# A change to a kernel

A Trainium2 kernel in raw Bass. Each change is traced through the code before it is run; then its result is given, and at the end why.

## The inputs

From the reference program:

~~~python
kernel_name = 'mk_gps_d1_gnn_r8_e88e23'
~~~

The reference program's inputs, by name, type and shape:

~~~text
x: float32 [6250, 256]
src: int32 [100000]
dst: int32 [100000]
L0_gnn_W1: float32 [256, 256]
L0_gnn_att_src1: float32 [4, 64]
L0_gnn_att_dst1: float32 [4, 64]
L0_gnn_b1: float32 [256]
L0_gnn_W2: float32 [256, 256]
L0_gnn_att_src2: float32 [4, 64]
L0_gnn_att_dst2: float32 [4, 64]
L0_gnn_b2: float32 [256]
L0_mix_Wqkv: float32 [1536, 256]
L0_mix_Wout: float32 [256, 512]
L0_mix_bout: float32 [256]
L0_ffn_gate_w: float32 [256, 16]
L0_ffn_gate_b: float32 [16]
L0_ffn_w1: float32 [16, 256, 512]
L0_ffn_b1: float32 [16, 512]
L0_ffn_w2: float32 [16, 512, 256]
L0_ffn_b2: float32 [16, 256]
L0_ffn_gamma: float32 [256]
L0_ffn_beta: float32 [256]
~~~

## The kernel

This version passes the check below. Parts that the changes do not touch are left out, as marked.

~~~python
from contextlib import ExitStack
import numpy as np
import concourse.bass as bass
from concourse import mybir
F32 = mybir.dt.float32
BF16 = mybir.dt.bfloat16
I32 = mybir.dt.int32
U32 = mybir.dt.uint32
ALU = mybir.AluOpType
ACT = mybir.ActivationFunctionType
AX = mybir.AxisListType
ds = bass.ds
P = 128
N = 6250
E = 100000
C = 256
H = 4
CH = C // H
NT = (N + P - 1) // P
LAST = N - (NT - 1) * P
KT = 8
CE = KT * P
SLOTS = 3
# ... lines 24 to 26 left out
GW = C + H
# ... lines 28 to 36 left out
NX = 16
FF = 512
A2 = 2 * N
XT = (A2 + NX * (P - 1)) // P
# ... lines 41 to 44 left out
class Chain:
    def __init__(self, eng, sem):
        self.eng, self.sem, self.base, self.n = eng, sem, 0, 0
    def link(self, ins):
        self.n += 1
        ins.then_inc(self.sem, 1)
        self.eng.wait_ge(self.sem, self.base + self.n)
    def hold(self, ins, tick):
        self.n += 1
        ins.then_inc(self.sem, 1)
        hold(self.eng, self.sem, self.base + self.n, tick)
    def at(self, base):
        self.base, self.n = base, 0
def rows_of(i):
    return LAST if isinstance(i, int) and i == NT - 1 else P
# ... lines 60 to 77 left out
BUFS = 4
def tiles(eng, *stages):
    def told(step):
        return lambda i, q, u: step(i, q)
    skewed(eng, NT, BUFS, BUFS, 1, [(o, told(step)) for o, step in stages])
def uses(q, n=NT):
    return len(range(q, n, BUFS))
def later(i, n):
    return not isinstance(i, int) or i >= n
def build(nc, a, out):
    dram = {}
    def scratch(name, shape, dt=F32):
        dram[name] = nc.dram_tensor(name, shape, dt, kind="Internal").ap()
        return dram[name]
# ... lines 92 to 98 stand in the diff
        def sb(name, shape, dt=F32, ctx=top):
            return ctx.enter_context(nc.sbuf_tensor(name, shape, dt))
        def stage(program, *args):
            own = []
            def sem(name):
                own.append(nc.alloc_semaphore(name=name))
                return own[-1]
            program(nc, *args, sem)
            nc.clear_and_free_semaphores(own)
            nc.all_engine_barrier()
        ident = sb("ident", [P, P])
# ... lines 110 to 120 stand in the diff
            identb = sb("identb", [P, P], BF16, gnn)
            iota = sb("iota", [P, P], BF16, gnn)
            mixM = sb("mixM", [P, 2, C], F32, gnn)
            dotsT = sb("dotsT", [P, 4, P], F32, gnn)
            wkvT = w1[:, 0:2]
            sq, ks = w1[:, 2], w1[:, 3, 0]
            vs = [w1[:, 11 + b, 0] for b in range(SLOTS)]
# ... lines 128 to 143 left out
            edges = (identb, iota, acc, own, peak, parts, windows)
            stage(prepare_edges, a, srcp, ident, identb, ones, iota, eps, code, lower, upper, first_tile, passes)
            stage(project_inputs, a, xnT_d, table[0], ident, eps, acc, dtab, dotsT, wkvT, wq, woutT)
            stage(bounds, 0, ident, ones, acc, dtab, own, peak, parts, wide)
            stage(maxima, 0, srcp, table[0], ident, identb, iota, own, peak, parts, wide, windows)
            stage(gat_edges, 0, srcp, table[0], *edges, attention)
            stage(project_hidden, a, table[1], ident, acc, dtab, w1, weights_in)
# ... lines 151 to 162 stand in the diff
    with ExitStack() as ctx:
        def sb(name, shape, dt=F32):
            return ctx.enter_context(nc.sbuf_tensor(name, shape, dt))
        iota_i = sb("iota_i", [P, P], I32)
        partition_i = sb("partition_i", [P, 1], I32)
        partition = sb("partition", [P, 1])
# ... lines 169 to 176 left out
        rows = sb("rows", [1, 2 * P])
# ... lines 178 to 186 left out
        s = {n: sem("e_" + n) for n in ("filled", "loaded", "stored", "consts", "steps", "turned", "rowed", "spread", "tiled", "zeroed")}
        block = ctx.enter_context(nc.Block())
# ... lines 189 to 191 left out
        def _(sp):
            sp.dma_start(srcp[0:E].rearrange("(p f) -> p f", p=P // 4), a["src"].rearrange("(p f) -> p f", p=P // 4)).then_inc(s["stored"], 16)
            sp.wait_ge(s["filled"], 3)
            sp.dma_start(srcp[E:NC * CE].rearrange("(p t) -> p t", t=KT), zero_i[0:P - REST, :]).then_inc(s["stored"], 16)
            sp.dma_start(dst_i[:, 0:FULL * KT].rearrange("p (k t) -> p k t", t=KT), whole).then_inc(s["loaded"], 16)
            sp.dma_start(dst_i[0:REST, FULL * KT:NC * KT], part).then_inc(s["loaded"], 16)
            sp.dma_start(by_chunk_i[0:FULL, :], a["dst"][0:FULL * CE].rearrange("(k e) -> k e", e=CE)).then_inc(s["loaded"], 16)
            sp.dma_start(by_chunk_i[FULL:NC, 0:REST * KT], a["dst"][FULL * CE:E].rearrange("(k e) -> k e", k=1)).then_inc(s["loaded"], 16)
            sp.wait_ge(s["stored"], 32)
        @block.gpsimd
        def _(pool):
            pool.memset(ones[:], 1.0)
            pool.memset(eps[:], EPS)
            pool.memset(ident[:], 0.0).then_inc(s["zeroed"], 1)
            pool.iota(iota_i[:], pattern=[[1, P]], base=0, channel_multiplier=0)
            pool.iota(partition_i[:], pattern=[[0, 1]], base=0, channel_multiplier=1)
            pool.wait_ge(s["zeroed"], 1)
            pool.affine_select(out=ident[:], in_=ident[:], compare_op=ALU.not_equal, fill=1.0, base=0,
                               pattern=[[-1, P]], channel_multiplier=1).then_inc(s["consts"], 1)
# ... lines 211 to 253 left out
        def _(pe):
            pe.wait_ge(s["consts"], 1)
            pe.wait_ge(s["tiled"], 1)
            pe.transpose(ps[0:1, 0:P], ends[:, 0:1], ident[:])
            pe.transpose(ps[0:1, P:2 * P], ends[:, 1:2], ident[:]).then_inc(s["turned"], 1)
            pe.wait_ge(s["rowed"], 1)
            pe.matmul(ps2[:, 0:2 * NC], ones[0:1, :], spread_row[:].rearrange("o a k -> o (a k)"), start=True, stop=True).then_inc(s["spread"], 1)
def project_inputs(nc, a, xnT_d, table, ident, eps, acc, dtab, dotsT, wkvT, wq, woutT, sem):
    with ExitStack() as ctx:
        def sb(name, shape, dt=F32):
            return ctx.enter_context(nc.sbuf_tensor(name, shape, dt))
        def pb(name, shape):
            return ctx.enter_context(nc.psum_tensor(name, shape, F32))
# ... lines 267 to 281 left out
        loaded, steps, turned, moved = sem("i_loaded"), sem("i_steps"), sem("i_turned"), sem("i_moved")
        first_block = ExitStack()
        block = first_block.enter_context(nc.Block())
        @block.sync
        def _(sp):
            sp.dma_start(wext[:, :, 0:C], a["L0_gnn_W1"].rearrange("(k p) n -> p k n", p=P)).then_inc(loaded, 16)
            sp.dma_start(att[:, 0, :], a["L0_gnn_att_src1"].rearrange("(o h) c -> o (h c)", o=1).to_broadcast([P, C])).then_inc(loaded, 16)
            sp.dma_start(att[:, 1, :], a["L0_gnn_att_dst1"].rearrange("(o h) c -> o (h c)", o=1).to_broadcast([P, C])).then_inc(loaded, 16)
            sp.dma_start(wkv[:], a["L0_mix_Wqkv"][MI:3 * MI, :].rearrange("(k p) c -> p k c", p=P)).then_inc(loaded, 16)
            sp.dma_start(wq, a["L0_mix_Wqkv"][0:MI, :].rearrange("(k p) c -> p k c", p=P)).then_inc(loaded, 16)
            sp.dma_start(wout[:], a["L0_mix_Wout"].rearrange("(k p) c -> p k c", p=P)).then_inc(loaded, 16)
# ... lines 293 to 331 left out
        def _(sp):
            def load(i, q):
                r = rows_of(i)
                if later(i, BUFS):
                    sp.wait_ge(s["xn"], i - BUFS + 1)
                sp.dma_start(x[0:r, q, :], a["x"][ds(i * P, r), :]).then_inc(s[f"x_in{q}"], 16)
            tiles(sp, (0, load))
        @block2.gpsimd
        def _(pool):
            def store_h(i, q):
                pool.wait_ge(s["h_out"], i * 2 + 2)
                pool.dma_start(table[ds(i * P, P), :], acc[:, ds(i, 1), :].rearrange("p o f -> p (o f)")).then_inc(s["h_stored"], 16)
            tiles(pool, (0, store_h))
            pool.wait_ge(s["h_stored"], 16 * NT)
# ... lines 346 to 362 left out
        def _(act):
# ... lines 364 to 370 left out
            def turned(i, q):
# ... lines 372 to 409 left out
def bounds(nc, layer, ident, ones, acc, dtab, own, peak, parts, wide, sem):
    with ExitStack() as ctx:
        def sb(name, shape, dt=F32):
            return ctx.enter_context(nc.sbuf_tensor(f"{name}_{layer}", shape, dt))
# ... lines 414 to 422 left out
        s = {n: sem(f"bd{layer}_{n}") for n in ("steps", "ends", "turned", "diagonal", "spread")}
        block = ctx.enter_context(nc.Block())
# ... lines 425 to 449 left out
        def _(pe):
            pe.wait_ge(s["ends"], 1)
            pe.transpose(ps[0:2 * H, 0:P], ends[:], ident[:]).then_inc(s["turned"], 1)
            pe.wait_ge(s["diagonal"], 1)
            pe.matmul(ps[:, 256:256 + 2 * H], ones[0:2 * H, :], diag[:], start=True, stop=True).then_inc(s["spread"], 1)
# ... lines 455 to 457 left out
def maxima(nc, layer, srcp, table, ident, identb, iota, own, peak, parts, wide, windows, sem):
    with ExitStack() as ctx:
        def sb(name, shape, dt=F32):
            return ctx.enter_context(nc.sbuf_tensor(f"{name}_{layer}", shape, dt))
        def pb(name, shape, dt=F32):
            return ctx.enter_context(nc.psum_tensor(f"{name}_{layer}", shape, dt))
# ... lines 464 to 470 left out
        hot = sb("mx_hot", [P, KT, P], BF16)
        hotT = sb("mx_hotT", [P, KT, P], BF16)
        away = sb("mx_away", [P, KT, P])
        target = sb("mx_target", [P, KT, H])
# ... lines 475 to 485 left out
        block = ctx.enter_context(nc.Block())
# ... lines 487 to 497 left out
        def _(sp):
            def step(g, c):
                sp.wait_ge(s["read"], g + 1)
                sp.dma_start(idx[:], srcp[ds(c * CE, CE)].rearrange("(p t) -> p t", t=KT)).then_inc(s["idx_in"], 16)
            with far(sp):
                passes_over(sp, lambda r: None, step)
        @block.gpsimd
        def _(pool):
            def step(g, c):
                hold(pool, s["idx_in"], g * 16 + 16, s["tick"])
                for k in range(KT):
                    pool.indirect_dma_start(out=G[:, k, :], out_offset=None, in_=table,
                                            in_offset=bass.IndirectOffsetOnAxis(ap=idx[:, k:k + 1], axis=0)).then_inc(s["g_in"], 16)
            with far(pool):
                passes_over(pool, lambda r: None, step)
# ... lines 513 to 520 left out
                    dve.tensor_scalar(hot[:, k, :], iota[:], code_r[:, ds(c * KT + k, 1)], None, ALU.is_equal).then_inc(s["hot"], 1)
# ... lines 522 to 561 left out
        def _(act):
            def step(g, c):
                act.wait_ge(s["turned"], g + 1)
                act.activation(hotT[:], psT[:], ACT.Copy).then_inc(s["hotT"], 1)
            with far(act):
                passes_over(act, lambda r: None, step)
# ... lines 568 to 586 left out
def gat_edges(nc, layer, srcp, table, identb, iota, acc, own, peak, parts, windows, attention, sem):
    with ExitStack() as ctx:
        def sb(name, shape, dt=F32):
            return ctx.enter_context(nc.sbuf_tensor(f"{name}_{layer}", shape, dt))
        def pb(name, shape, dt=F32):
            return ctx.enter_context(nc.psum_tensor(f"{name}_{layer}", shape, dt))
# ... lines 593 to 597 left out
        hot = sb("hot", [P, SLOTS, KT, P], BF16)
        hotf = sb("hotf", [P, SLOTS, KT, P])
        hotT = sb("hotT", [P, SLOTS, KT, P], BF16)
        both = sb("both_e", [P, 2 * KT, H])
# ... lines 602 to 607 left out
        if attention:
            xnT_d, eps, wkvT, wq, woutT, zmix, sq, ks, vs, xnT, dotsT, mixM = attention
# ... lines 610 to 616 left out
        block = ctx.enter_context(nc.Block())
        def chunks(eng, begin, end, *stages):
            rounds = eng.value_load(passes[0:1, 0:1], min_val=1, max_val=NT)
            with eng.Fori(0, rounds) as r:
                def told(step):
# ... lines 622 to 637 left out
        def _(sp):
            def load(g, c, q, par, use):
                sp.wait_ge(s["logits"], g + 1)
                sp.dma_start(idx[:, q, :], srcp[ds(c * CE, CE)].rearrange("(p t) -> p t", t=KT)).then_inc(s[f"idx_in{q}"], 16)
            def load_x(t, i, b, use):
                sp.wait_ge(s["values_ps"], t + 1)
                sp.wait_ge(s["keys_ps"], t + 1)
                sp.dma_start(xnT[b], xnT_d[ds(i, 1), :, :].rearrange("o p f -> (o p) f")).then_inc(s[f"xn_in{b}"], 16)
            chunks(sp, new_pass(sp), nothing, (0, load), (0, load_x, True))
        @block.gpsimd
        def _(pool):
            def gather(g, c, q, par, use):
                pool.wait_ge(s[f"idx_in{q}"], 16 * use + 16)
                hold(pool, s["added"], g + 1, s["tick"])
                for k in range(KT):
                    pool.indirect_dma_start(out=G[:, q, k, :], out_offset=None, in_=table,
                                            in_offset=bass.IndirectOffsetOnAxis(ap=idx[:, q, k:k + 1], axis=0)).then_inc(s[f"g_in{q}"], 16)
            chunks(pool, nothing, nothing, (0, gather))
        @block.vector
        def _(dve):
            dve.sem_inc(s["logits"], SLOTS)
            dve.sem_inc(s["target_read"], 1)
            dve.sem_inc(s["acc"], 4)
# ... lines 661 to 671 left out
            target, maximum = (both[:].rearrange("p (k g) h -> p k g h", g=2)[:, :, g, :] for g in range(2))
            def one_hot(g, c, q, par, use):
                for k in range(KT):
                    dve.tensor_scalar(hot[:, q, k, :], iota[:], code_r[:, ds(c * KT + k, 1)], None, ALU.is_equal).then_inc(s["hot"], 1)
# ... lines 676 to 690 left out
                dve.tensor_tensor(f, f, w, ALU.mult).then_inc(s["scaled"], 1)
            def gain(g, c, q, par, use):
                first = dve.value_load(window_tile[0:1, ds(c, 1)], min_val=0, max_val=NT)
                dve.wait_ge(s["added"], g + 1 + SLOTS)
                for half_of, mask in enumerate((lower, upper)):
                    dve.wait_ge(s["acc"], g * 2 + 4)
                    into = acc[:, ds(first + half_of, 1), :].rearrange("p o f -> p (o f)")
                    dve.scalar_tensor_tensor(into, psA[:, par, 0:GW], mask[:, ds(c, 1)], into, ALU.mult, ALU.add).then_inc(s["acc"], 1)
# ... lines 699 to 729 left out
        def _(act):
# ... lines 731 to 737 left out
            def turned(g, c, q, par, use):
# ... lines 739 to 814 left out
def project_hidden(nc, a, table, ident, acc, dtab, w1, weights_in, sem):
    with ExitStack() as ctx:
        def sb(name, shape, dt=F32):
            return ctx.enter_context(nc.sbuf_tensor(name, shape, dt))
# ... lines 819 to 828 left out
        block = ctx.enter_context(nc.Block())
# ... lines 830 to 842 left out
        def _(dve):
# ... lines 844 to 847 left out
            def scale(i, q):
                if later(i, 2):
                    dve.wait_ge(s["turned"], i - 1)
                dve.tensor_tensor(h[:, q % 2, :].rearrange("p (h c) -> p h c", h=H), acc[:, ds(i, 1), 0:C].rearrange("p o (h c) -> p (o h) c", h=H),
                                  rden[:, ds(i, 1), :].rearrange("p o (h c) -> p (o h) c", c=1).to_broadcast([P, H, CH]), ALU.mult).then_inc(s["hidden"], 1)
            tiles(dve, (0, scale))
        @block.scalar
        def _(act):
            act.wait_ge(s["loaded"], 80)
            for e in range(0, NX, 4):
                act.dma_start(w1[:, e:e + 4, :, :], a["L0_ffn_w1"][e:e + 4].rearrange("e (k p) f -> p e k f", p=P)).then_inc(weights_in, 16)
            def relu(i, q):
                act.wait_ge(s["turned"], i + 1)
                if later(i, 2):
                    act.wait_ge(s["projected"], i - 1)
                for kc in range(2):
                    act.activation(hT[:, q % 2, kc, :], psX[:, q % 2, kc * P:(kc + 1) * P], ACT.Relu, bias=bias[:, kc:kc + 1]).then_inc(s["relu"], 1)
            def copies(i, q):
                act.wait_ge(s["projected"], i + 1)
                act.activation(acc[:, ds(i, 1), :].rearrange("p o f -> p (o f)"), psH[:, q % 2, 0:GW], ACT.Copy).then_inc(s["out"], 1)
                act.activation(dtab[:, ds(i, 1), :].rearrange("p o f -> p (o f)"), psH[:, q % 2, GW:HW], ACT.Copy).then_inc(s["out"], 1)
            tiles(act, (0, relu), (1, copies))
        @block.tensor
        def _(pe):
            def turn(i, q):
                pe.wait_ge(s["hidden"], i + 1)
                if later(i, 2):
                    pe.wait_ge(s["relu"], i * 2 - 2)
                for kc in range(2):
                    ins = pe.transpose(psX[:, q % 2, kc * P:(kc + 1) * P], h[:, q % 2, kc * P:(kc + 1) * P], ident[:])
                ins.then_inc(s["turned"], 1)
            def project(i, q):
                pe.wait_ge(s["relu"], i * 2 + 2)
                if later(i, 2):
                    pe.wait_ge(s["out"], i * 2 - 2)
                for kc in range(2):
# ... lines 884 to 890 stand in the diff
        bias = sb("cbias", [P, 2, C])
        beta = sb("cbeta", [P, C])
        gate = sb("gate", [P, 2, NX])
        gbias = sb("gbias", [P, NX])
        x = sb("cx", [P, BUFS, C])
        xb = sb("cxb", [P, BUFS, C])
# ... lines 897 to 903 left out
        xf = sb("cxf", [P, BUFS, C])
# ... lines 905 to 908 left out
        number = sb("number", [P, NX])
        top = sb("top", [P, NT, 2])
        which = sb("which", [P, NT, 2])
        gap = sb("gap", [P, NT])
        one = sb("one", [P, NT])
# ... lines 914 to 916 left out
        s = {n: sem("c_" + n) for n in ("loaded", "steps", "x0", "x1", "x2", "x3", "mixed", "gat", "y", "yb",
                                        "divided", "halves", "inverse", "stats", "root", "xf", "xf_out0", "xf_out1", "xf_out2", "xf_out3", "turned", "xfT",
                                        "gated", "logits", "number", "bias", "xb", "gap", "exp", "tick")}
        block = ctx.enter_context(nc.Block())
        @block.sync
        def _(sp):
            sp.dma_start(bias[:, 0, :], a["L0_gnn_b2"].rearrange("(o c) -> o c", o=1).to_broadcast([P, C])).then_inc(s["loaded"], 16)
            sp.dma_start(bias[:, 1, :], a["L0_mix_bout"].rearrange("(o c) -> o c", o=1).to_broadcast([P, C])).then_inc(s["loaded"], 16)
            sp.dma_start(beta[:], a["L0_ffn_beta"].rearrange("(o c) -> o c", o=1).to_broadcast([P, C])).then_inc(s["loaded"], 16)
            sp.dma_start(gate[:], a["L0_ffn_gate_w"].rearrange("(k p) e -> p k e", p=P)).then_inc(s["loaded"], 16)
            sp.dma_start(gbias[:], a["L0_ffn_gate_b"].rearrange("(o e) -> o e", o=1).to_broadcast([P, NX])).then_inc(s["loaded"], 16)
            def load(i, q):
# ... lines 929 to 933 left out
                sp.dma_start(xnT[:, q, :, :].rearrange("p k f -> p (k f)"), xnT_d[ds(i, 1), :, :].rearrange("o p f -> (o p) f")).then_inc(s[f"x{q}"], 16)
# ... lines 935 to 976 left out
        def _(dve):
# ... lines 978 to 981 left out
            def divide(i, q):
                if later(i, BUFS):
                    dve.wait_ge(s["y"], i - BUFS + 1)
                dve.tensor_tensor(gat[:, q, :].rearrange("p (h c) -> p h c", h=H), acc[:, ds(i, 1), 0:C].rearrange("p o (h c) -> p (o h) c", h=H),
                                  rden[:, ds(i, 1), :].rearrange("p o (h c) -> p (o h) c", c=1).to_broadcast([P, H, CH]), ALU.mult).then_inc(s["divided"], 1)
# ... lines 987 to 990 left out
            def add_mix(i, q):
                dve.wait_ge(s["gat"], i + 1)
                dve.wait_ge(s["mixed"], i + 1)
                if later(i, BUFS):
                    dve.wait_ge(s["xf"], i - BUFS + 1)
# ... lines 996 to 1003 left out
            def invert(i, q):
                dve.wait_ge(s["root"], i + 1)
                dve.reciprocal(rs[:, q, 1:2], rs[:, q, 0:1]).then_inc(s["inverse"], 1)
            def normalise(i, q):
                dve.wait_ge(s["inverse"], i + 1)
                if later(i, BUFS):
                    dve.wait_ge(s["turned"], i - BUFS + 1)
                    dve.wait_ge(s[f"xf_out{q}"], (i - q) * 8)
                dve.tensor_scalar(xf[:, q, :], y[:, q, :], mv[:, q, 0:1], rs[:, q, 1:2], ALU.subtract, ALU.mult).then_inc(s["xf"], 1)
# ... lines 1013 to 1016 left out
            for k in range(2):
                l = masked if k else logits
                h = hot[:, :, k, :]
                chain.link(dve.tensor_reduce(top[:, :, k], l[:], AX.X, ALU.max))
                chain.link(dve.tensor_tensor(h, l[:], top[:, :, k:k + 1].to_broadcast([P, NT, NX]), ALU.not_equal))
                chain.link(dve.scalar_tensor_tensor(h, h, float(NX), wide, ALU.mult, ALU.add))
                chain.link(dve.tensor_reduce(which[:, :, k], h, AX.X, ALU.min))
                chain.link(dve.tensor_tensor(h, wide, which[:, :, k:k + 1].to_broadcast([P, NT, NX]), ALU.is_equal))
                if k == 0:
                    chain.link(dve.scalar_tensor_tensor(masked[:], h, -3e38, logits[:], ALU.mult, ALU.add))
# ... lines 1027 to 1034 stand in the diff
                act.wait_ge(s["stats"], i + 1)
                act.activation(rs[:, q, 0:1], mv[:, q, 1:2], ACT.Sqrt, bias=eps[:, 0:1]).then_inc(s["root"], 1)
            def turned(i, q):
                act.wait_ge(s["turned"], i + 1)
                if later(i, 2):
                    act.wait_ge(s["gated"], i - 1)
                act.activation(xfT[:, q % 2, :, :].rearrange("p k f -> p (k f)"), psT[:, q % 2, 0:2 * P], ACT.Copy).then_inc(s["xfT"], 1)
            def gates(i, q):
                act.wait_ge(s["gated"], i + 1)
# ... lines 1044 to 1078 stand in the diff
        part_i = sb("part_i", [P, NT, 2], I32)
        slot = sb("slot", [P, NT, 2])
# ... lines 1081 to 1095 stand in the diff
            for e in range(0, NX, 4):
# ... lines 1097 to 1102 stand in the diff
            pool.iota(across_i[:], pattern=[[1, P]], base=0, channel_multiplier=0).then_inc(s["consts"], 1)
            pool.iota(number_i[:], pattern=[[P, NT]], base=1, channel_multiplier=1).then_inc(s["consts"], 1)
# ... lines 1105 to 1126 stand in the diff
            dve.sem_inc(s["both"], 1)
            dve.memset(prev[:], 0.0)
            dve.wait_ge(s["ranked"], 1)
            for n, (lo, hi) in enumerate(parts):
                w = (hi - lo) * NX
                chain.link(dve.tensor_copy(rank[:, lo:hi, :].rearrange("p t e -> p (t e)"), ps[n][:, 0:w]))
                chain.link(dve.tensor_copy(total[:, :, lo:hi].rearrange("p e t -> p t e"), ps[2 + n][:, 0:w].rearrange("p (t e) -> p t e", e=NX)))
            chain.link(dve.tensor_tensor_scan(carry.rearrange("p e t -> p (e t)"), ones[:, 0:1].to_broadcast([P, NX * NT]),
                                              total.rearrange("p e t -> p (e t)"), 0.0, ALU.mult, ALU.add))
            chain.link(dve.tensor_copy(prev[:, 1:NX], carry[:, 0:NX - 1, NT - 1]))
            chain.link(dve.scalar_tensor_tensor(count[:], carry[:, :, NT - 1], float(P - 1), prev[:], ALU.add, ALU.subtract))
            chain.link(dve.tensor_tensor(carry, carry, total, ALU.subtract))
            chain.link(dve.tensor_copy(count_i[:], count[:]))
            chain.link(dve.tensor_scalar(count_i[:], count_i[:], 7, None, ALU.arith_shift_right))
# ... lines 1141 to 1146 stand in the diff
            chain.link(dve.tensor_tensor(rank, rank, first[:].rearrange("p (o e) -> p o e", o=1).to_broadcast([P, NT, NX]), ALU.add))
            for k in range(2):
                chain.link(dve.tensor_tensor(picked, rank, hot[:, :, k, :], ALU.mult))
                chain.link(dve.tensor_reduce(row[:, :, k], picked, AX.X, ALU.add))
# ... lines 1151 to 1177 stand in the diff
            pe.transpose(psB[:, 0:NX * FF // P], b1, ident[0:NX * FF // P, 0:NX * FF // P]).then_inc(s["b1T"], 1)
            pe.wait_ge(s["consts"], 3)
            pe.wait_ge(s["both"], 1)
            for n, (lo, hi) in enumerate(parts):
                w = (hi - lo) * NX
                rhs = both[:, lo:hi, :].rearrange("p t e -> p (t e)")
# ... lines 1184 to 1214 stand in the diff
                return lambda j, q, u: step(j, q)
            skewed(eng, XT, BUFS, BUFS, 0, [(n, told(step)) for n, step in stages])
        def expert_of(eng, j):
            return eng.value_load(expert[0:1, ds(j, 1)], min_val=0, max_val=NX - 1)
        @block.sync
        def _(sp):
            def bias(j, q):
                e = expert_of(sp, j)
                if later(j, 2):
                    sp.wait_ge(s["o"], j - 1)
                sp.dma_start(b2[:, q % 2, :], a["L0_ffn_b2"][ds(e, 1), :].to_broadcast([P, C])).then_inc(s[f"b2_{q % 2}"], 16)
            pairs(sp, (0, bias))
        @block.scalar
        def _(act):
            def turned(j, q):
                act.wait_ge(s["turned"], j + 1)
                if later(j, 2):
                    act.wait_ge(s["hid_ps"], j - 1)
                act.activation(xT[:, q % 2, :, :].rearrange("p k f -> p (k f)"), psX[:, q % 2, 0:2 * P], ACT.Copy).then_inc(s["xT"], 1)
            def weights(j, q):
                e = expert_of(act, j)
                if later(j, 2):
                    act.wait_ge(s["hid_ps"], j - 1)
                act.activation(w1e[:, q % 2, :, :].rearrange("p k f -> p (k f)"), w1[:, ds(e, 1), :, :].rearrange("p o k f -> p (o k f)"), ACT.Copy).then_inc(s["w1e"], 1)
            def scale(j, q):
                act.wait_ge(s["o"], j + 1)
                if later(j, 2):
                    act.wait_ge(s["summed"], (j - 1) * 16)
                act.activation(scaled[:, q % 2, :], o[:, q % 2, 0:C], ACT.Copy, scale=weight[:, ds(j, 1)]).then_inc(s["scaled"], 1)
            act.wait_ge(weights_in, 128)
# ... lines 1245 to 1250 stand in the diff
                if later(j, 2):
                    dve.wait_ge(s["o_ps"], j - 1)
                for k in range(FF // P):
                    dve.tensor_scalar(hidT[:, q % 2, k * P:(k + 1) * P], psH[:, q % 2, k * P:(k + 1) * P],
                                      b1T[:, ds(e, 1), k:k + 1].rearrange("p o k -> p (o k)"), 0.0, ALU.add, ALU.max).then_inc(s["hidT"], 1)
            def number(j, q):
                if later(j, BUFS):
                    hold(dve, s["turned"], j - BUFS + 1, s["tick"])
                dve.tensor_copy(source[:, q:q + 1], token[:, ds(j, 1)]).then_inc(s["source"], 1)
            def number_again(j, q):
                if later(j, 2):
                    hold(dve, s["summed"], (j - 1) * 16, s["tick"])
                dve.tensor_copy(target[:, q % 2:q % 2 + 1], token[:, ds(j, 1)]).then_inc(s["target"], 1)
            def result(j, q):
                dve.wait_ge(s["o_ps"], j + 1)
                dve.wait_ge(s[f"b2_{q % 2}"], (j - q % 2) * 8 + 16)
                if later(j, 2):
# ... lines 1268 to 1274 stand in the diff
                pe.wait_ge(s[f"x{q}"], (j - q) * 4 + 16)
                if later(j, 2):
                    pe.wait_ge(s["xT"], j - 1)
                for kc in range(2):
                    ins = pe.transpose(psX[:, q % 2, kc * P:(kc + 1) * P], x[:, q, kc * P:(kc + 1) * P], ident[:])
                ins.then_inc(s["turned"], 1)
            def up(j, q):
                pe.wait_ge(s["xT"], j + 1)
                pe.wait_ge(s["w1e"], j + 1)
                if later(j, 2):
                    pe.wait_ge(s["hidT"], (j - 1) * (FF // P))
# ... lines 1286 to 1288 left out
                ins.then_inc(s["hid_ps"], 1)
            def down(j, q):
                e = expert_of(pe, j)
                pe.wait_ge(s["hidT"], (j + 1) * (FF // P))
# ... lines 1293 to 1297 left out
                ins.then_inc(s["o_ps"], 1)
            pe.wait_ge(weights_in, 128)
            pairs(pe, (0, turn), (3, down), (1, up))
        @block.gpsimd
        def _(pool):
            def gather(j, q):
                hold(pool, s["source"], j + 1, s["tick"])
                pool.indirect_dma_start(out=x[:, q, :], out_offset=None, in_=xf_d,
                                        in_offset=bass.IndirectOffsetOnAxis(ap=source[:, q:q + 1], axis=0)).then_inc(s[f"x{q}"], 16)
            def add(j, q):
                pool.wait_ge(s["scaled"], j + 1)
                if later(j, 1):
                    pool.wait_ge(s["summed"], j * 16)
# ... lines 1311 to 1317 stand in the diff
        def sb(name, shape, dt=F32):
            return ctx.enter_context(nc.sbuf_tensor(name, shape, dt))
        DEEP = 8
        gamma = sb("gamma", [P, C])
        moe = sb("fmoe", [P, DEEP, C])
        unit = sb("funit", [P, BUFS, C])
# ... lines 1324 to 1327 left out
        s = {n: sem("f_" + n) for n in ("loaded", "halves", "inverse", "scaled", "stats", "root", "scale", "unit", "o", "tick")}
        s.update({f"{n}{q}": sem(f"f_{n}{q}") for n in ("moe", "out") for q in range(DEEP)})
        block = ctx.enter_context(nc.Block())
        def told(step):
# ... lines 1332 to 1335 left out
        def _(sp):
            sp.dma_start(gamma[:], a["L0_ffn_gamma"].rearrange("(o e) -> o e", o=1).to_broadcast([P, C])).then_inc(s["loaded"], 16)
            def load(i, q):
                if later(i, DEEP):
                    sp.wait_ge(s["unit"], i - DEEP + 1)
                sp.dma_start(moe[:, q, :], moe_d[ds(i * P, P), :]).then_inc(s[f"moe{q}"], 16)
            deep(sp, (0, load))
        @block.gpsimd
        def _(pool):
            def store(i, q):
                r = rows_of(i)
                pool.wait_ge(s["o"], i + 1)
                pool.dma_start(out[ds(i * P, r), :], o[0:r, q, :]).then_inc(s[f"out{q}"], 16)
            deep(pool, (0, store))
            for q in range(DEEP):
                pool.wait_ge(s[f"out{q}"], 16 * len(range(q, NT, DEEP)))
        @block.scalar
        def _(act):
            def root(i, q):
                act.wait_ge(s["stats"], i + 1)
                act.activation(rs[:, q % BUFS, 0:1], mv[:, q % BUFS, 1:2], ACT.Sqrt, bias=eps[:, 0:1]).then_inc(s["root"], 1)
            def unit_rows(i, q):
                act.wait_ge(s["scale"], i + 1)
                if later(i, BUFS):
                    act.wait_ge(s["scaled"], i - BUFS + 1)
                act.activation(unit[:, q % BUFS, :], moe[:, q, :], ACT.Identity, bias=rs[:, q % BUFS, 2:3], scale=rs[:, q % BUFS, 1:2]).then_inc(s["unit"], 1)
            deep(act, (3, unit_rows), (1, root))
# ... lines 1363 to 1377 left out
                dve.scalar_tensor_tensor(rs[:, q % BUFS, 2:3], mv[:, q % BUFS, 0:1], -1.0, rs[:, q % BUFS, 1:2], ALU.mult, ALU.mult).then_inc(s["scale"], 1)
# ... lines 1379 to 1382 left out
                dve.tensor_tensor(o[:, q, :], unit[:, q % BUFS, :], gamma[:], ALU.mult).then_inc(s["scaled"], 1)
# ... lines 1384 to 1391 left out
def kernel(**inputs):
# ... lines 1393 to 1398 left out
    for name in _INS:
        array = _np.ascontiguousarray(inputs[name])
        arrays[f"in_{name}"] = array
        args[name] = nc.dram_tensor(f"in_{name}", array.shape, _mybir.dt.from_np(array.dtype), kind="ExternalInput").ap()
# ... lines 1403 to 1406 left out
~~~

## The check

Each version is built for the chip and then run in the instruction-level simulator with its race detector on. The run must end, and the outputs must be finite and agree with the reference within bounds. A version can fail by a data race, a semaphore race, a deadlock, NaN or inf, wrong values, a read of memory that it has not written, or a refusal by the build. The simulator fills memory that was never written with NaN and refuses most reads of bytes that still belong to an earlier tile.

## Change 1, to the kernel above

~~~diff
--- before.py
+++ after.py
@@ -92,7 +92,7 @@
     srcp = scratch("srcp", (NC * CE,), I32)
     xnT_d = scratch("xnT_d", (NT, P, C))
     table = [scratch("table0", (NT * P, GW)), scratch("table1", (NT * P, GW))]
-    xf_d = scratch("xf_d", ((NT + 1) * P, C))
+    xf_d = scratch("xf_d", ((NT + 1) * P, GW))
     moe_d = scratch("moe_d", ((NT + 1) * P, C))
     weights_in = nc.alloc_semaphore(name="weights_in")
     with ExitStack() as top:
@@ -110,11 +110,11 @@
         ones = sb("ones", [P, P])
         eps = sb("eps", [P, 1])
         token = sb("slot_token", [P, XT], I32)
-        weight = sb("slot_weight", [P, XT])
+        expert_f = sb("expert_f", [P, XT])
         expert = sb("expert", [1, XT], I32)
+        extra = sb("extra", [P, NT + 1, 4])
         w1e = sb("w1e", [P, 2, 2, FF])
         hot = w1e[:].rearrange("p a k f -> p (a k f)")[:, 0:NT * 2 * NX].rearrange("p (t k e) -> p t k e", k=2, e=NX)
-        share = sb("share", [P, NT, 2])
         w1 = sb("w1", [P, NX, 2, FF])
         acc = sb("acc", [P, NT + 2, GW])
         with ExitStack() as gnn:
@@ -151,12 +151,12 @@
             stage(bounds, 1, ident, ones, acc, dtab, own, peak, parts, wide)
             stage(maxima, 1, srcp, table[1], ident, identb, iota, own, peak, parts, wide, windows)
             stage(gat_edges, 1, srcp, table[1], *edges, None)
-            stage(combine, a, xnT_d, xf_d, moe_d, ident, eps, acc, mixM, hot, share)
+            stage(combine, a, xnT_d, xf_d, moe_d, ident, eps, acc, mixM, hot, extra)
         with ExitStack() as ffn:
             w2 = sb("w2", [P, NX, FF // P, C], F32, ffn)
             b1T = sb("b1T", [P, NX, FF // P], F32, ffn)
-            stage(order, a, ident, ones, hot, share, token, weight, expert, w1e, w2, b1T, weights_in)
-            stage(experts, a, xf_d, moe_d, ident, expert, token, weight, w1, w1e, w2, b1T, acc, weights_in)
+            stage(order, a, xf_d, ident, ones, hot, extra, token, expert_f, expert, w1e, w2, b1T, weights_in)
+            stage(experts, a, xf_d, moe_d, ident, expert, expert_f, token, w1, w1e, w2, b1T, acc, weights_in)
         stage(finish, a, moe_d, out, eps, acc)
     nc.clear_and_free_semaphores([weights_in])
 def prepare_edges(nc, a, srcp, ident, identb, ones, iota, eps, code, lower, upper, first_tile, passes, sem):
@@ -884,7 +884,7 @@
                     ins = pe.matmul(psH[:, q % 2, 0:HW], hT[:, q % 2, kc, :], wext[:, kc, :], start=(kc == 0), stop=(kc == 1))
                 ins.then_inc(s["projected"], 1)
             tiles(pe, (0, turn), (1, project))
-def combine(nc, a, xnT_d, xf_d, moe_d, ident, eps, acc, mixM, hot, share, sem):
+def combine(nc, a, xnT_d, xf_d, moe_d, ident, eps, acc, mixM, hot, extra, sem):
     with ExitStack() as ctx:
         def sb(name, shape, dt=F32):
             return ctx.enter_context(nc.sbuf_tensor(name, shape, dt))
@@ -1027,8 +1027,12 @@
             dve.tensor_tensor(gap[:], top[:, :, 1], top[:, :, 0], ALU.subtract).then_inc(s["gap"], 1)
             dve.wait_ge(s["exp"], 1)
             chain.link(dve.tensor_scalar(one[:], gap[:], 1.0, None, ALU.add))
-            chain.link(dve.reciprocal(share[:, :, 0], one[:]))
-            chain.link(dve.tensor_tensor(share[:, :, 1], share[:, :, 0], gap[:], ALU.mult))
+            chain.link(dve.reciprocal(one[:], one[:]))
+            chain.link(dve.tensor_tensor(extra[:, 0:NT, 0], one[:], gap[:], ALU.mult))
+            dve.tensor_tensor(extra[:, 0:NT, 1], one[:], extra[:, 0:NT, 0], ALU.subtract)
+            dve.tensor_copy(extra[:, 0:NT, 2], which[:, :, 0])
+            dve.memset(extra[:, 0:NT, 3], 0.0)
+            dve.memset(extra[:, NT, :], 0.0)
         @block.scalar
         def _(act):
             def root(i, q):
@@ -1044,35 +1048,38 @@
                 act.activation(logits[:, ds(i, 1), :].rearrange("p o f -> p (o f)"), psG[:, q % 2, 0:NX], ACT.Copy).then_inc(s["logits"], 1)
             def store(i, q):
                 act.wait_ge(s["xf"], i + 1)
-                act.dma_start(xf_d[ds(i * P, P), :], xf[:, q, :]).then_inc(s[f"xf_out{q}"], 16)
+                act.dma_start(xf_d[ds(i * P, P), 0:C], xf[:, q, :]).then_inc(s[f"xf_out{q}"], 16)
                 act.dma_start(moe_d[ds(i * P, P), :], xf[:, q, :]).then_inc(s[f"xf_out{q}"], 16)
             tiles(act, (7, gates), (3, root), (6, turned), (6, store))
             for rows in (xf_d, moe_d):
-                act.dma_start(rows[NT * P:(NT + 1) * P, :], xf[:, (NT - 1) % BUFS, :]).then_inc(s[f"xf_out{(NT - 1) % BUFS}"], 16)
+                act.dma_start(rows[NT * P:(NT + 1) * P, 0:C], xf[:, (NT - 1) % BUFS, :]).then_inc(s[f"xf_out{(NT - 1) % BUFS}"], 16)
             act.wait_ge(s["gap"], 1)
             act.activation(gap[:], gap[:], ACT.Exp).then_inc(s["exp"], 1)
             for q in range(BUFS):
                 act.wait_ge(s[f"xf_out{q}"], 32 * uses(q) + (32 if q == (NT - 1) % BUFS else 0))
-def order(nc, a, ident, ones, hot, share, token, weight, expert, w1e, w2, b1T, weights_in, sem):
+def order(nc, a, xf_d, ident, ones, hot, extra, token, expert_f, expert, w1e, w2, b1T, weights_in, sem):
     with ExitStack() as ctx:
         def sb(name, shape, dt=F32):
             return ctx.enter_context(nc.sbuf_tensor(name, shape, dt))
+        GROUP = 3
+        groups = [range(g, min(g + GROUP, NT)) for g in range(0, NT, GROUP)]
         rest = w1e[:].rearrange("p a k f -> p (a k f)")[:, NT * 2 * NX:]
         b1, across, before, number = rest[0:NX * FF // P, 0:P], rest[:, P:2 * P], rest[:, 2 * P:3 * P], rest[:, 3 * P:3 * P + NT]
-        work = sb("order_work", [P, 4 * NT * NX + 128])
+        work = sb("order_work", [P, 4 * NT * NX])
         size = NT * NX
         rank, both = (work[:, o:o + size].rearrange("p (t e) -> p t e", e=NX) for o in (0, 3 * size))
         total, carry = (work[:, o:o + size].rearrange("p (e t) -> p e t", t=NT) for o in (size, 2 * size))
         picked = both
-        at_slot = work[:, 0:4 * P].rearrange("p (b k f) -> p b k f", b=2, k=2)
-        at_tile = work[:, 4 * P:4 * P + 8 * XT].rearrange("p (b k a f) -> p b k a f", b=2, k=2, a=2)
-        past = work[0:1, 4 * P + 8 * XT:4 * P + (8 + NX) * XT].rearrange("o (t e) -> o t e", e=NX)
+        slots = work[:, 0:4 * GROUP * P].rearrange("p (b m f) -> p b m f", b=2, f=P)
+        places = work[:, 4 * GROUP * P:4 * GROUP * (P + XT)].rearrange("p (b m f) -> p b m f", b=2, f=XT)
         none, found = work[:, 0:XT], work[:, XT:2 * XT]
         prev = sb("xprev", [P, NX])
         count = sb("xcount", [P, NX])
         count_i = sb("xcount_i", [P, NX], I32)
         ntiles = sb("ntiles", [P, NX])
         upto = sb("upto", [P, NX])
+        upto_e = sb("upto_e", [NX, 1])
+        past = sb("past", [NX, XT])
         first = sb("xfirst", [P, NX])
         row = sb("row", [P, NT, 2])
         row_i = sb("row_i", [P, NT, 2], I32)
@@ -1081,15 +1088,20 @@
         tile = sb("tile", [P, NT, 2])
         number_i = sb("onumber_i", [P, NT], I32)
         across_i = sb("across_i", [P, P], I32)
-        owner = sb("owner", [1, XT])
         spare = sb("ospare", [P, 1])
         ps = [ctx.enter_context(nc.psum_tensor(f"ops{n}", [P, 512], F32)) for n in range(4)]
         psL = ctx.enter_context(nc.psum_tensor("opsL", [P, 512], F32))
         psB = ctx.enter_context(nc.psum_tensor("opsB", [P, 512], F32))
-        s = {n: sem("o_" + n) for n in ("consts", "steps", "both", "ranked", "pads", "rows", "tokens", "shares", "listed", "b1", "b1T")}
+        psE = ctx.enter_context(nc.psum_tensor("opsE", [P, 512], F32))
+        s = {n: sem("o_" + n) for n in ("consts", "steps", "both", "ranked", "pads", "slots", "places", "tokens", "listed", "b1", "b1T", "extra",
+                                        "upto", "column", "past", "owner")}
         block = ctx.enter_context(nc.Block())
         HALF = (NT + 1) // 2
         parts = ((0, HALF), (HALF, NT))
+        @block.sync
+        def _(sp):
+            sp.dma_start(xf_d.rearrange("(t p) c -> p t c", p=P)[:, :, C:GW], extra[:]).then_inc(s["extra"], 16)
+            sp.wait_ge(s["extra"], 16)
         @block.scalar
         def _(act):
             act.dma_start(b1, a["L0_ffn_b1"].rearrange("e (k p) -> (e k) p", p=P)).then_inc(s["b1"], 16)
@@ -1097,6 +1109,11 @@
                 act.dma_start(w2[:, e:e + 4, :, :], a["L0_ffn_w2"][e:e + 4].rearrange("e (k p) f -> p e k f", p=P)).then_inc(weights_in, 16)
             act.wait_ge(s["b1T"], 1)
             act.activation(b1T[:].rearrange("p e k -> p (e k)"), psB[:, 0:NX * FF // P], ACT.Copy)
+            for g, group in enumerate(groups):
+                act.wait_ge(s["places"], g + 1)
+                for m, i in enumerate(group):
+                    pair = places[:, g % 2, 2 * m:2 * m + 2, :]
+                    act.activation(pair, pair, ACT.Copy, scale=number[:, i:i + 1]).then_inc(s["tokens"], 1)
         @block.gpsimd
         def _(pool):
             pool.memset(before, 1.0).then_inc(s["pads"], 1)
@@ -1105,22 +1122,13 @@
             pool.wait_ge(s["pads"], 1)
             pool.affine_select(out=before, in_=before, compare_op=ALU.is_gt, fill=0.0, base=0,
                                pattern=[[1, P]], channel_multiplier=-1).then_inc(s["consts"], 1)
-            pool.wait_ge(s["rows"], 1)
-            def shares(i, q):
-                if later(i, 2):
-                    pool.wait_ge(s["listed"], i - 1)
-                for k in range(2):
-                    pool.tensor_scalar(at_tile[:, q % 2, k, 1, :], across[:, 0:XT], tile[:, ds(i, 1), k:k + 1].rearrange("p o f -> p (o f)"),
-                                       share[:, ds(i, 1), k:k + 1].rearrange("p o f -> p (o f)"), ALU.is_equal, ALU.mult).then_inc(s["shares"], 1)
-            for i in range(NT):
-                shares(i, i % BUFS)
         @block.vector
         def _(dve):
             chain = Chain(dve, s["steps"])
             dve.wait_ge(s["consts"], 3)
             chain.link(dve.tensor_copy(number, number_i[:]))
             dve.tensor_scalar(spare[:], number[:, 0:1], float(N), None, ALU.add)
-            chain.link(dve.tensor_copy(across[:], across_i[:]))
+            chain.link(dve.tensor_copy(across, across_i[:]))
             end = hot[:, NT - 1, :, :].rearrange("p s e -> p (s e)")
             chain.link(dve.tensor_scalar(end, end, before[:, LAST:LAST + 1], None, ALU.mult))
             chain.link(dve.tensor_tensor(both, hot[:, :, 0, :], hot[:, :, 1, :], ALU.add))
@@ -1141,6 +1149,7 @@
             chain.link(dve.tensor_copy(ntiles[:], count_i[:]))
             chain.link(dve.memset(first[:], 1.0))
             chain.link(dve.tensor_tensor_scan(upto[:], first[:], ntiles[:], 0.0, ALU.mult, ALU.add))
+            dve.sem_inc(s["upto"], 1)
             chain.link(dve.tensor_tensor(first[:], upto[:], ntiles[:], ALU.subtract))
             chain.link(dve.scalar_tensor_tensor(first[:], first[:], float(P), prev[:], ALU.mult, ALU.subtract))
             chain.link(dve.tensor_tensor(rank, rank, carry.rearrange("p e t -> p t e"), ALU.add))
@@ -1151,27 +1160,26 @@
             chain.link(dve.tensor_copy(row_i[:], row[:]))
             chain.link(dve.tensor_scalar(part_i[:], row_i[:], 7, None, ALU.arith_shift_right))
             chain.link(dve.tensor_copy(tile[:], part_i[:]))
-            dve.sem_inc(s["rows"], 1)
             chain.link(dve.tensor_scalar(part_i[:], row_i[:], P - 1, None, ALU.bitwise_and))
             chain.link(dve.tensor_copy(slot[:], part_i[:]))
-            def tokens(i, q):
-                if later(i, 2):
-                    dve.wait_ge(s["listed"], i - 1)
-                for k in range(2):
-                    dve.tensor_scalar(at_slot[:, q % 2, k, :], across[:], slot[:, ds(i, 1), k:k + 1].rearrange("p o f -> p (o f)"), None, ALU.is_equal)
-                    dve.tensor_scalar(at_tile[:, q % 2, k, 0, :], across[:, 0:XT], tile[:, ds(i, 1), k:k + 1].rearrange("p o f -> p (o f)"),
-                                      number[:, ds(i, 1)], ALU.is_equal, ALU.mult).then_inc(s["tokens"], 1)
-            tiles(dve, (0, tokens))
-            chain.link(dve.tensor_tensor(past, across[0:1, 0:XT].rearrange("o (t e) -> o t e", e=1).to_broadcast([1, XT, NX]),
-                                         upto[0:1, :].rearrange("o (t e) -> o t e", t=1).to_broadcast([1, XT, NX]), ALU.is_ge))
-            chain.link(dve.tensor_reduce(owner[:], past, AX.X, ALU.add))
-            chain.link(dve.tensor_scalar(owner[:], owner[:], float(NX - 1), None, ALU.min))
-            dve.tensor_copy(expert[:], owner[:])
+            for g, group in enumerate(groups):
+                n, lo, hi = 2 * len(group), group[0], group[-1] + 1
+                if g >= 2:
+                    dve.wait_ge(s["listed"], groups[g - 2][-1] + 1)
+                for into, width, at, told in ((places, XT, tile, "places"), (slots, P, slot, "slots")):
+                    dve.tensor_tensor(into[:, g % 2, 0:n, :], across[:, 0:width].rearrange("p (m f) -> p m f", m=1).to_broadcast([P, n, width]),
+                                      at[:, lo:hi, :].rearrange("p t (k f) -> p (t k) f", f=1).to_broadcast([P, n, width]), ALU.is_equal).then_inc(s[told], 1)
+                if g == 2:
+                    dve.wait_ge(s["column"], 1)
+                    chain.link(dve.tensor_copy(upto_e[:], psE[0:NX, 0:1]))
+                    dve.tensor_scalar(past[:], across[0:NX, 0:XT], upto_e[:, 0:1], None, ALU.is_ge).then_inc(s["past"], 1)
+            dve.wait_ge(s["owner"], 1)
+            chain.link(dve.tensor_scalar(expert_f[:], psE[:, P:P + XT], float(NX - 1), None, ALU.min))
+            dve.tensor_copy(expert[:], expert_f[0:1, :])
             dve.wait_ge(s["listed"], NT)
             chain.link(dve.tensor_scalar(none, psL[:, 0:XT], 0.0, spare[:, 0:1], ALU.is_equal, ALU.mult))
             chain.link(dve.scalar_tensor_tensor(found, psL[:, 0:XT], -1.0, none, ALU.add, ALU.add))
             dve.tensor_copy(token[:], found)
-            dve.tensor_copy(weight[:], psL[:, XT:2 * XT])
         @block.tensor
         def _(pe):
             pe.wait_ge(s["b1"], 16)
@@ -1184,31 +1192,37 @@
                 pe.matmul(ps[n][:, 0:w], before, rhs, start=True, stop=True)
                 ins = pe.matmul(ps[2 + n][:, 0:w], ones[:], rhs, start=True, stop=True)
             ins.then_inc(s["ranked"], 1)
-            def lists(i, q):
-                r = rows_of(i)
-                pe.wait_ge(s["tokens"], i * 2 + 2)
-                pe.wait_ge(s["shares"], i * 2 + 2)
-                for k in range(2):
-                    ins = pe.matmul(psL[:, 0:2 * XT], at_slot[0:r, q % 2, k, :], at_tile[0:r, q % 2, k, :, :].rearrange("p a f -> p (a f)"),
-                                    start=(not later(i, 1) and k == 0), stop=(r == LAST and k == 1), skip_group_check=True)
-                ins.then_inc(s["listed"], 1)
-            tiles(pe, (0, lists))
-def experts(nc, a, xf_d, moe_d, ident, expert, token, weight, w1, w1e, w2, b1T, acc, weights_in, sem):
+            pe.wait_ge(s["upto"], 1)
+            pe.transpose(psE[0:NX, 0:P], upto[:], ident[:]).then_inc(s["column"], 1)
+            for g, group in enumerate(groups):
+                pe.wait_ge(s["slots"], g + 1)
+                for m, i in enumerate(group):
+                    r = rows_of(i)
+                    pe.wait_ge(s["tokens"], i + 1)
+                    for k in range(2):
+                        ins = pe.matmul(psL[:, 0:XT], slots[0:r, g % 2, 2 * m + k, :], places[0:r, g % 2, 2 * m + k, :],
+                                        start=(i == 0 and k == 0), stop=(i == NT - 1 and k == 1), skip_group_check=True)
+                    ins.then_inc(s["listed"], 1)
+                if g == 3:
+                    pe.wait_ge(s["past"], 1)
+                    pe.matmul(psE[:, P:P + XT], ones[0:NX, :], past[:], start=True, stop=True).then_inc(s["owner"], 1)
+def experts(nc, a, xf_d, moe_d, ident, expert, expert_f, token, w1, w1e, w2, b1T, acc, weights_in, sem):
     with ExitStack() as ctx:
         def sb(name, shape, dt=F32):
             return ctx.enter_context(nc.sbuf_tensor(name, shape, dt))
         def pb(name):
             return ctx.enter_context(nc.psum_tensor(name, [P, 2, 512], F32))
-        x = sb("xx", [P, BUFS, C])
+        x = sb("xx", [P, BUFS, GW])
         xT = sb("xxT", [P, 2, 2, P])
         hidT = sb("hidT", [P, 2, FF])
         b2 = sb("xb2", [P, 2, C])
         scaled = sb("xscaled", [P, 2, C])
+        weight = sb("xweight", [P, XT])
         source = sb("xsource", [P, BUFS], I32)
         target = sb("xtarget", [P, 2], I32)
         o = acc[:, NT:NT + 2, :]
         psX, psH, psO = pb("xpsX"), pb("xpsH"), pb("xpsO")
-        s = {n: sem("x_" + n) for n in ("x0", "x1", "x2", "x3", "turned", "xT", "w1e", "hid_ps", "hidT", "o_ps", "o", "b2_0", "b2_1", "scaled", "summed", "source", "target", "tick")}
+        s = {n: sem("x_" + n) for n in ("x0", "x1", "x2", "x3", "turned", "xT", "w1e", "hid_ps", "hidT", "o_ps", "o", "b2_0", "b2_1", "scaled", "summed", "source", "target", "share", "tick")}
         block = ctx.enter_context(nc.Block())
         def pairs(eng, *stages):
             def told(step):
@@ -1245,6 +1259,12 @@
             pairs(act, (0, weights), (0, turned), (3, scale))
         @block.vector
         def _(dve):
+            share = Chain(dve, s["share"])
+            def shares(j, q):
+                share.at(j)
+                dve.wait_ge(s[f"x{q}"], (j - q) * 4 + 16)
+                share.link(dve.scalar_tensor_tensor(weight[:, ds(j, 1)], x[:, q, C + 2:C + 3], expert_f[:, ds(j, 1)], x[:, q, C + 1:C + 2], ALU.is_equal, ALU.mult))
+                dve.tensor_tensor(weight[:, ds(j, 1)], weight[:, ds(j, 1)], x[:, q, C:C + 1], ALU.add)
             def relu(j, q):
                 e = expert_of(dve, j)
                 dve.wait_ge(s["hid_ps"], j + 1)
@@ -1268,7 +1288,7 @@
                     dve.wait_ge(s["scaled"], j - 1)
                 dve.tensor_tensor(o[:, q % 2, 0:C], psO[:, q % 2, 0:C], b2[:, q % 2, :], ALU.add).then_inc(s["o"], 1)
             dve.wait_ge(weights_in, 128)
-            pairs(dve, (0, number), (3, number_again), (3, result), (1, relu))
+            pairs(dve, (0, number), (6, number_again), (6, result), (3, shares), (4, relu))
         @block.tensor
         def _(pe):
             def turn(j, q):
@@ -1311,7 +1331,7 @@
                 hold(pool, s["target"], j + 1, s["tick"])
                 pool.indirect_dma_start(out=moe_d, out_offset=bass.IndirectOffsetOnAxis(ap=target[:, q % 2:q % 2 + 1], axis=0),
                                         in_=scaled[:, q % 2, :], in_offset=None, compute_op=ALU.add).then_inc(s["summed"], 16)
-            pairs(pool, (0, gather), (3, add))
+            pairs(pool, (0, gather), (6, add))
             pool.wait_ge(s["summed"], 16 * XT)
 def finish(nc, a, moe_d, out, eps, acc, sem):
     with ExitStack() as ctx:
~~~

### Trace

1. The hunks in order.
 - `xf_d` rows widen from C=256 to GW=260.
 - `weight` and `share` leave the top level. `expert_f` [P,113] and `extra` [P,50,4] enter it.
 - The calls and signatures of `combine`, `order` and `experts` change.
 - The tail of `combine` fills `extra`; its stores go to columns `0:C`.
 - `order` gets `slots`/`places` views, `upto_e`, `past`, `psE`, an SP DMA, ACT scaling, grouped DVE compares, and new semaphores. The Pool `shares` and the `owner` tile go.
 - `experts` gets wider `x`, a local `weight`, the step `shares`, and new lags on DVE and Pool.

2. Arguments. The call `order, a, xf_d, ident, ones, hot, extra, token, expert_f, expert, ...` matches its signature, as does `experts, a, xf_d, moe_d, ident, expert, expert_f, token, ...`. `combine` swaps `share` for `extra` in the same place.

3. `extra`. `one` = 1/(1+e^gap) in place, linked. Column 0 is `one*gap`, the second share, linked. Column 1 is first share minus second and reads only linked values. Column 2 is `which[:, :, 0]`, linked inside the k loop. Column 3 and tile NT are zeroed. All 50×4 elements are written. The last four DVE instructions carry no increment; `stage` ends in `nc.all_engine_barrier()`, and the reader is SP in the next stage.

4. DMA of `extra`. The destination view is [128, 50, 4], matching `extra[:]`. That is 6400 runs of 16 bytes, 400 per engine, far below the 65,535 descriptors that the Trainium skill (DMA: Bandwidth & Descriptors) allows. `combine` wrote columns 0:256 for all 50 tiles, so each gathered row of 260 is defined. SP waits for 16 before the block ends.

5. Views in `order`. `work` has 4·49·16 = 3136 columns. `slots` takes 0..1536 = 2·6·128. `places` takes 1536..2892 = 2·6·113. They overlay `rank`, `total`, `carry` and `both`. PE's reads of `both` ended before `ranked`, on which DVE waits; DVE's own uses are linked before `tile` and `slot` exist. In `w1e`, `rest` has 2048−1568 = 480 columns, and `number` ends at 433. `none`/`found` use 0..226, over `slots`, only after `wait_ge(s["listed"], NT)`. No live bytes are overwritten.

6. Group loop. NT=49 gives 17 groups, the last holding only tile 48.
 - g=0: DVE writes `places`, then `slots`, each [P,6,width]. ACT waits places≥1 and scales three pairs, tokens 1..3. PE waits slots≥1 and tokens≥i+1, giving listed 1..3.
 - g=2: DVE waits listed≥3, so buffer 0 is free of PE; ACT's in-place writes preceded PE's reads through `tokens`.
 - g=16: DVE waits `groups[14][-1]+1` = 45, n=2, lo=48, hi=49. PE uses 106 partitions and stops at i=48.
 Operands: `at[:, lo:hi, :]` is contiguous, so (t k) merges. Row 2m+k is tile i, choice k, the row PE reads.

7. Could `column`, `past` and `owner` close a cycle? PE transposes `upto` before any list matmul, needing only `upto`. DVE at g=2 needs listed≥3, which PE gives at g=0, then `column`. PE waits `past` only after group 3's matmuls; DVE produced it at g=2, and then needs listed≥6, already given. `owner` is awaited after the DVE loop, while PE gives it after group 3. No cycle.

8. `psE` values. The transpose puts `upto` into rows 0..15; column 0 is copied to `upto_e`, linked. `past[e,t]` = t≥upto[e]. `ones[0:16,:]` with `past` sums over 16 partitions and lands on all 128 partitions at columns 128..241, one bank. The PE write waits on `past`, issued after the linked PSUM read; DVE's read waits on `owner`. So no bank collision. PSUM tensors are 4+1+1+1 = 7 of 8 banks. The `start` on `psE` clears only its own bank's bits by the Trainium skill (PSUM), leaving `psL`'s accumulation intact.

9. Space in `order`, which is tight. Top and ffn, padded to 32 bytes: 512+512+32+3·480+800+8192+65536+53056+65536+256 = 195872. Locals: 12544 + 6·64 + 32 + 480 + 5·416 + 224 + 512 + 32 = 16288. The sum is 212160, under 224−16 KiB, about 208 KiB. The old form was 195488 + 16768 = 212256, so it shrank. `experts`: 195872 + 4160+2048+4096+2048+2048+480+32+32 = 210816. It fits. The gnn stages grow by about 400 bytes; their total is left out.

10. `shares`. `share.at(j)` then link waits share≥j+1; j earlier increments plus this one make exactly that. `(x[C+2] == expert_f[j]) * x[C+1] + x[C]` gives the first share if the tile's expert is the first choice, else the second. The iota behind `wide` is left out; a base of 0 is assumed. Pad slots have token N+p, up to 6377 < 6400; their weight may now be nonzero, but those `moe_d` rows are never stored to `out`, since `rows_of` cuts the last tile.

11. Is `x` slot q overwritten while `shares(j)` reads it? Gather(j+4) holds for source≥j+5, from `number(j+4)` at DVE step j+4; `shares(j)` was issued in step j+3. The Trainium skill (PSUM page) gives VectorE a strict FIFO queue, and its VectorE page has the next operation start only when the pipe empties, apart from unheld neighbours. The unincremented add is followed by `relu(j-1)` in the same step before `number(j+4)`, so its read is well past. The increment of `x{q}` for j+4 also comes after DVE's wait for j. Closed.

12. `weight` for ACT: scale(j) waits o≥j+1 from result(j), at DVE step j+6; `shares(j)` is three steps earlier on the same queue. Its column is not rewritten.

13. Deadlock with new lags. DVE step u: number(u), number_again(u−6), result(u−6), shares(u−3), relu(u−4). PE: turn(u), down(u−3), up(u−1). ACT: weights(u), turned(u), scale(u−3). Pool: gather(u), add(u−6). Take DVE step 16.
 - number(16): turned≥13, so turn(12), PE step 12; before it up(10) needs relu(8), DVE step 12, and down(8) needs relu(8). Met.
 - number_again(10): add(8), Pool step 14, needs source 14 and scale(8), which needs result(8), DVE step 14. Met.
 - result(10): down(10), PE step 13, needs relu(10), DVE step 14, and turn(13), which needs gather(13) and ACT turned(11).
 - ACT turned(11), step 11, follows scale(7), which needs result(7), DVE step 13. Met.
 - shares(13): gather(13) follows add(6), which needs result(6), DVE step 12. Met.
 - relu(12): up(12), PE step 13, needs xT 13, so ACT turned(12), after scale(8), DVE step 14. Met.
 Each need points to an earlier DVE step. The first trips only drop waits, and the last drain the same order. Lines 1293 to 1297 of `down` are left out; a wait there on o≥j−1 would be met at DVE step j+4.

14. Weighing. No fault was found. The riskiest new access is DVE's read of `x[:, q, C:C+3]` against gather(j+4), closed by `hold(pool, s["source"], j + 1, s["tick"])` behind the DVE queue order. Residual doubt lies in the unseen `wide` base and the gnn space. The forecast is a pass.

Verdict before the run: it passes the check (chance of passing: 86 in 100).

### Result

The version passed the check. It also gave the right result on a Trainium2 chip.

## Why change 1 passed

A near version produced NaN or inf:

~~~text
NonfiniteError: xf_d has 128 nan elements, 0.38461538461538464% of the runs that the gather moves
~~~

From that version to this one:

~~~diff
--- before.py
+++ after.py
@@ -113,5 +113,5 @@
         expert_f = sb("expert_f", [P, XT])
         expert = sb("expert", [1, XT], I32)
-        extra = sb("extra", [P, NT + 1, 3])
+        extra = sb("extra", [P, NT + 1, 4])
         w1e = sb("w1e", [P, 2, 2, FF])
         hot = w1e[:].rearrange("p a k f -> p (a k f)")[:, 0:NT * 2 * NX].rearrange("p (t k e) -> p t k e", k=2, e=NX)
@@ -1032,4 +1032,5 @@
             dve.tensor_tensor(extra[:, 0:NT, 1], one[:], extra[:, 0:NT, 0], ALU.subtract)
             dve.tensor_copy(extra[:, 0:NT, 2], which[:, :, 0])
+            dve.memset(extra[:, 0:NT, 3], 0.0)
             dve.memset(extra[:, NT, :], 0.0)
         @block.scalar
@@ -1100,5 +1101,5 @@
         @block.sync
         def _(sp):
-            sp.dma_start(xf_d.rearrange("(t p) c -> p t c", p=P)[:, :, C:C + 3], extra[:]).then_inc(s["extra"], 16)
+            sp.dma_start(xf_d.rearrange("(t p) c -> p t c", p=P)[:, :, C:GW], extra[:]).then_inc(s["extra"], 16)
             sp.wait_ge(s["extra"], 16)
         @block.scalar
~~~

The easiest place to break is the width of the gathered row. `x` is `[P, BUFS, GW]`, and `gather` moves whole rows of `xf_d`, 260 elements. Of the last four columns the arithmetic uses only `x[:, q, C:C+3]`, so column C+3 is pure padding that still travels.

`combine` stores only columns `0:C` of `xf_d`, in all 50 tiles. The rest must come from `extra`: `sb("extra", [P, NT + 1, 4])`, its fourth column zeroed by `dve.memset(extra[:, 0:NT, 3], 0.0)`, tile NT by `dve.memset(extra[:, NT, :], 0.0)`, and all four columns sent by the SP DMA to `[:, :, C:GW]`. The wait for 16 and the stage barrier put this before any gather.

The near version kept `extra` three wide and sent `C:C + 3`, so column 259 of each row was never written. Its message fits exactly: one gather moves 128 rows of 260, which is 33280 elements, and 128 NaN among them is 1/260 = 0.3846%, one element per row.

The deciding rule is the stated check: unwritten memory is NaN, and the message shows it counted over what the gather moves, read or not. No printed line of `experts` computes on that column. The near version was not run on the chip.

The trace in hindsight. The forecast was right. Steps 3 and 4 decided it: all 50×4 elements of `extra` are written, so "each gathered row of 260 is defined". Step 14 ranked the slot reuse of `x` as riskier than this padding column.

Step 13 is false at "needs source 14": `gather(14)`, ahead of `add(8)` in Pool step 14, holds for `source` ≥ 15, from `number(14)` in DVE step 14. That is still before step 16, so the deadlock argument stands.

Step 10 assumed a base of 0 behind `wide`, step 9 lacked the gnn total, and step 13 guessed at a wait in `down`. The pass settles all three for the check, and the right chip result agrees.

To carry over. When a DRAM row that a gather moves whole is widened, check that every column, padding included, is written in every row before the first gather, even columns that no later instruction reads.
